# A change to a kernel

A Trainium2 kernel in raw Bass. Each change is traced through the code before it is run; then its result is given, and at the end why.

## The inputs

From the reference program:

~~~python
kernel_name = 'mk_vit_tower_postln_d4_tok_img1024_r4_0de6cd'
~~~

The reference program's inputs, by name, type and shape:

~~~text
x: float32 [32, 3, 96, 96]
L0_tok_W: float32 [256, 768]
L0_tok_b: float32 [256]
L0_tok_cls_token: float32 [1, 1, 256]
L0_tok_pos_embedding: float32 [1, 37, 256]
L0_attn_Wq: float32 [256, 256]
L0_attn_Wk: float32 [256, 256]
L0_attn_Wv: float32 [256, 256]
L0_attn_Wout: float32 [256, 256]
L0_attn_bout: float32 [256]
L0_ffn_Wr: float32 [256, 8]
L0_ffn_Wg: float32 [8, 256, 512]
L0_ffn_Wu: float32 [8, 256, 512]
L0_ffn_Wd: float32 [8, 512, 256]
L1_attn_splat_positions: float32 [64, 256]
L1_attn_splat_log_scales: float32 [64]
L1_attn_splat_amplitudes: float32 [64]
L1_attn_Wv: float32 [256, 256]
L1_attn_Wo: float32 [256, 256]
L1_ffn_w_gate: float32 [16, 256]
L1_ffn_w1_e: float32 [16, 128, 256]
L1_ffn_w3_e: float32 [16, 128, 256]
L1_ffn_w2_e: float32 [16, 256, 128]
L1_ffn_w1_s: float32 [256, 256]
L1_ffn_w3_s: float32 [256, 256]
L1_ffn_w2_s: float32 [256, 256]
L2_attn_Wq: float32 [256, 256]
L2_attn_Wk: float32 [256, 256]
L2_attn_Wv: float32 [256, 256]
L2_attn_Wf1: float32 [256, 32]
L2_attn_Wf2: float32 [32, 512]
L2_attn_Wg1: float32 [256, 32]
L2_attn_Wg2: float32 [32, 256]
L2_attn_Wo: float32 [256, 256]
L2_attn_norm_w: float32 [256]
L2_ffn_w_gate: int32 [768, 256]
L2_ffn_w_up: int32 [768, 256]
L2_ffn_w_down: int32 [256, 768]
L3_attn_Wqkv_w: float32 [768, 256]
L3_attn_Wqkv_b: float32 [768]
L3_attn_conv_w: float32 [256, 256, 3]
L3_attn_conv_b: float32 [256]
L3_attn_out_w: float32 [256, 256]
L3_attn_out_b: float32 [256]
L3_ffn_r1_w: float32 [128, 262]
L3_ffn_r1_b: float32 [128]
L3_ffn_r2_w: float32 [32, 128]
L3_ffn_w_up: float32 [32, 1024, 256]
L3_ffn_w_down: float32 [32, 256, 512]
L3_ffn_a_up: float32 [16, 256, 256]
L3_ffn_a_down: float32 [16, 256, 128]
~~~

## The kernel

This version passes the check below. Parts that the changes do not touch are left out, as marked.

~~~python
from contextlib import ExitStack
import numpy as np
import concourse.bass as bass
from concourse import mybir
F32 = mybir.dt.float32
I32 = mybir.dt.int32
U32 = mybir.dt.uint32
ALU = mybir.AluOpType
ACT = mybir.ActivationFunctionType
AX = mybir.AxisListType.X
LAYERS = 8
P = 128
B = 32
T = 37
SP = 64
D = 256
KD = D // P
NG = 4
GI = B // NG
GN = GI * T
NT = B * T
NP = B // 2
HEADS = 16
HD = 16
CP = T + 2
UNIT = 6 * P
RING = 4 * UNIT
AR = 19600
LEVELS = 6
LN_EPS = 1e-5
FFNS = {"L0": (8, 4), "L1": (18, 1), "L3": (16, 1)}
CONST = {}
def build_constants():
# ... lines 34 to 66 left out
    at = 0
# ... lines 68 to 76 left out
def bcast(ap, at, n):
    dims = list(ap.ap)
    return bass.AP(ap.tensor, ap.offset, dims[:at + 1] + [[0, n]] + dims[at + 1:])
def tower(nc, inp, out, scratch):
    ctx = ExitStack()
    with ctx:
        def sb(name, shape, dt=F32):
            return ctx.enter_context(nc.sbuf_tensor(name, shape, dt))
        def sem(name):
            return ctx.enter_context(nc.semaphore(name))
        hP = sb("hP", [P, KD, B, SP])
# ... lines 88 to 91 left out
        ring = sb("ring", [P, 2, RING])
        cst = sb("cst", [P, CONSTS.shape[1]])
        wA = sb("wA", [P, 6656])
        arena = sb("arena", [P, AR])
        zcol = sb("zcol", [P, 1])
        epscol = sb("epscol", [P, 1])
        PS = ctx.enter_context(nc.psum_tensor("PS", [P, 8, 512], F32))
        def const(name):
            at, n = CONST[name]
            return cst[:, at:at + n]
        ident = const("ident")
# ... lines 103 to 111 left out
        def hpair(k, p):
            return hP[:, k, 2 * p:2 * p + 2, :].rearrange("q a t -> q (a t)")
# ... lines 114 to 120 left out
        dve_step = sem("dve_step")
# ... lines 122 to 132 left out
        def dve_then(ins):
            steps["dve"] += 1
            ins.then_inc(dve_step, 1)
            nc.vector.wait_ge(dve_step, steps["dve"])
# ... lines 137 to 140 left out
        def block_before(eng, n):
            eng.wait_ge(h_ready, NG * (n + 1))
# ... lines 143 to 159 left out
        def ln_dve(layer):
            v = nc.vector
            for g in range(NG):
# ... lines 163 to 165 left out
                v.tensor_tensor(xc[:, :, sl], acc[:, :, sl], bcast(PS[:, g, 0:GN], 0, KD),
                                ALU.subtract).then_inc(xc_ready, 1)
# ... lines 168 to 175 left out
        def ln_act(layer):
            a = nc.scalar
            for g in range(NG):
                n = NG * layer + g + 1
                sl = slice(g * GN, (g + 1) * GN)
                a.wait_ge(xc_ready, n)
                a.activation(acc[:, :, sl], xc[:, :, sl], ACT.Square).then_inc(sq_ready, 1)
            for g in range(NG):
                n = NG * layer + g + 1
                sl = slice(g * GN, (g + 1) * GN)
                a.wait_ge(var_ready, n)
                ins = a.activation(rs[:, sl], PS[:, NG + g, 0:GN], ACT.Ln, bias=epscol[:, 0:1])
            act_then(ins)
# ... lines 189 to 194 stand in the diff
            pool = nc.gpsimd
            pool.memset(hP[:, :, :, :], 0.0).then_inc(pads_zeroed, 1)
            pool.memset(aT[:, :, :, :], 0.0).then_inc(pads_zeroed, 1)
            pool.memset(zcol[:, :], 0.0).then_inc(pads_zeroed, 1)
            pool.memset(epscol[:, :], LN_EPS).then_inc(pads_zeroed, 1)
        def start_engine(eng):
            eng.wait_ge(cst_loaded, 16)
            eng.wait_ge(pads_zeroed, 4)
        GT = GI * (T - 1)
# ... lines 204 to 210 left out
        def tok_sync():
            sp = nc.sync
            sp.dma_start(wA[:, 0:6 * D + 2 * (T + 2)], inp["tok_w"]).then_inc(wA_loaded, 16)
            for g in range(NG):
                sp.dma_start(tok_x[:, g].rearrange("q k n -> q (k n)"), inp["patches"][g]).then_inc(x_loaded[g], 16)
# ... lines 216 to 257 left out
                    ins = v.scalar_tensor_tensor(out=compact(acc[:, c, g * GN:(g + 1) * GN]),
                                                 in0=compact(PS[:, 2 * g + c, 0:GN]), scalar=bias[c],
                                                 in1=hgroup(c, g), op0=ALU.add, op1=ALU.add)
                ins.then_inc(res_ready, 1)
# ... lines 262 to 297 stand in the diff
                        if n >= 4:
                            pe.wait_ge(qk_evac, m * NQK + n - 3)
                        for k in range(KD):
                            mm = pe.matmul(PS[:, n % 4, 0:GN], w[:, k, c * P:(c + 1) * P], hgroup(k, g),
# ... lines 302 to 314 stand in the diff
            for g in range(NG):
                for dst, bias, scale in ((q_s, qbias, 0.25), (k_s, kbias, 1.0)):
                    for c in range(4):
                        a.wait_ge(qk_ready, m * NQK + n + 1)
                        a.activation(dst[:, c, g * GN:(g + 1) * GN], PS[:, n % 4, 0:GN], ACT.Identity,
                                     bias=bias[c], scale=scale).then_inc(qk_evac, 1)
# ... lines 321 to 489 stand in the diff
        a0_wk = w0(1024).rearrange("q (k n) -> q k n", k=2)
        a0_wv = w0(512).rearrange("q (k n) -> q k n", k=2)
        a0_wo = w0(512).rearrange("q (k n) -> q k n", k=2)
        a0_b = w0(2)
        def block0_loads():
            block_before(nc.sync, 0)
            nc.sync.dma_start(wA[:, 0:w0.at], inp["attn0"]).then_inc(wA_loaded, 16)
        def block0_pe():
# ... lines 498 to 501 left out
            project_pe(a0_wo, lambda pe: pe.wait_ge(aT_ready, NP))
# ... lines 503 to 530 left out
        FFN_STEP, FFN_OG, FFN_RING, FFN_CB, FFN_END = {}, {}, {}, {}, {}
# ... lines 532 to 541 left out
        def ffn_loop(eng, n, body, last=None):
# ... lines 543 to 546 left out
        def ffn_sync(n, wait_combine):
            sp = nc.sync
            E, U, w, r = FFN[n]
            S = 2 * NG * U
            def weights(i, s):
                if n > 1 or not isinstance(i, int):
                    before = FFN_STEP[n] if isinstance(i, int) else FFN_STEP[n] + i * S - S + (s + 1) * NG * U
                    sp.wait_ge(ffn_down, before)
                src = inp[w][bass.ds(2 * i + s, 1)].rearrange("a q n -> q (a n)")
                sp.dma_start(ring[:, s, 0:U * UNIT], src).then_inc(ring_full[s], 16)
            def combine(i, s):
                if not isinstance(i, int):
                    sp.wait_ge(ffn_out, FFN_OG[n] + i * 2 * NG - 2 * NG + (s + 1) * NG)
                row = scratch[r, bass.ds(2 * i + s, 1), :]
                sp.dma_start(cb[:, s, :], row.broadcast_to([P, NT])).then_inc(cb_full[s], 16)
            for s in range(2):
                weights(0, s)
            wait_combine(sp)
# ... lines 565 to 570 left out
        def ffn_pe(n, weights_ready=None):
            pe = nc.tensor
            U = FFN[n][1]
            order = ffn_order(n)
            S = len(order)
            def body(i, first):
                base = FFN_STEP[n] + i * S
                ogs = FFN_OG[n] + i * 2 * NG
                def out_product(x, step, ogs):
# ... lines 580 to 583 left out
                    for c in range(KD):
                        at = u * UNIT + 4 * P + c * P
# ... lines 586 to 588 left out
                for x, (s, g, u) in enumerate(order):
# ... lines 590 to 597 left out
                    for b in range(2):
                        for k in range(KD):
                            at = u * UNIT + (2 * b + k) * P
# ... lines 601 to 611 left out
        def ffn_act(n):
            a = nc.scalar
            order = ffn_order(n)
            def body(i, first):
                for x in range(len(order)):
# ... lines 617 to 620 left out
                    a.activation(sg[:, x % 2, :], PS[:, 2 * (x % 2), 0:GN], ACT.Silu).then_inc(ffn_sg, 1)
# ... lines 622 to 627 left out
        def ffn_dve(n):
# ... lines 629 to 631 left out
            S = len(order)
            v.wait_ge(acc_begun, (n + 1) // 2)
            def body(i, first):
# ... lines 635 to 641 left out
                def add_output(s, g, i, peeled):
# ... lines 643 to 647 left out
                    src = PS[:, 4 + 2 * (g % 2):6 + 2 * (g % 2), 0:GN]
                    if r is None:
                        if s:
                            v.wait_ge(ffn_acc, og - 3)
                        v.tensor_tensor(tmp[:, g % 2], src, acc[:, :, sl], ALU.add).then_inc(ffn_out, 1)
# ... lines 653 to 657 left out
                    v.tensor_tensor(tmp[:, g % 2], src, bcast(cb[:, s, sl], 0, KD), ALU.mult).then_inc(ffn_out, 1)
                    v.wait_ge(ffn_out, og + 1)
                    v.tensor_tensor(acc[:, :, sl], acc[:, :, sl], tmp[:, g % 2], ALU.add).then_inc(ffn_acc, 1)
                for x, (s, g, u) in enumerate(order):
                    hidden(x)
                    if u == 0:
                        if x:
                            add_output(*order[x - 1][:2], i, first)
                        elif not first:
                            add_output(1, NG - 1, i - 1, False)
# ... lines 668 to 675 stand in the diff
            v.memset(reset, 1.0).then_inc(dve_step, 1)
            steps["dve"] += 1
            for i in range(R):
# ... lines 679 to 681 left out
            thr = per(m8[:, :, k - 1], E)
# ... lines 683 to 686 left out
            dve_then(v.tensor_reduce(room, gt, AX, ALU.add))
            dve_then(v.tensor_scalar(room, room, -1.0, float(k), ALU.mult, ALU.add))
            dve_then(v.tensor_tensor(pre, pre, per(room, E), ALU.is_le))
# ... lines 690 to 721 left out
        def combine_dve(c, E):
            v = nc.vector
            v.wait_ge(combT_ready, c + 1)
            src = PS[0:E, 0:4, :].rearrange("q b (a t) -> q (b a) t", t=SP)[:, :, 0:T]
            v.tensor_copy(g_T[0:E].rearrange("q (a t) -> q a t", t=T), src).then_inc(combT_copied, 1)
# ... lines 727 to 732 left out
        def block1_sync():
            nc.sync.dma_start(gate_w[:, :], inp["gates"]).then_inc(gate_loaded, 16)
# ... lines 735 to 743 left out
        def block1_act():
# ... lines 745 to 747 left out
            a.activation(tile3(g_e, 8), tile3(g_e, 8), ACT.Exp).then_inc(gate_exp, 1)
            ffn_act(1)
            ln_act(1)
        def block1_dve():
# ... lines 752 to 758 left out
            v.tensor_tensor(e, lg, per(g_m8[:, :, 0], 8), ALU.subtract).then_inc(gate_shifted, 1)
# ... lines 760 to 763 left out
            v.tensor_tensor(c, c, per(g_rec[:, 0:16], 8), ALU.mult).then_inc(comb_ready, 1)
# ... lines 765 to 800 left out
        def block2_sync():
            nc.sync.wait_ge(h_ready, NG * 2)
            nc.sync.dma_start(wA[:, 0:w2.at - D - 2], inp["splat"]).then_inc(wA_loaded, 16)
            nc.sync.dma_start(sp_p[0:S2, :], inp["splat_side"]).then_inc(wA_loaded, 16)
        def block2_pe():
# ... lines 806 to 825 left out
            def turn(p):
                if p >= 2:
                    pe.wait_ge(sp_gt_ready, p - 1)
                pe.transpose(PS[:, p % 2, 0:S2], sp_g[0:S2, 2 * p:2 * p + 2, :].rearrange("q a t -> q (a t)"),
                             ident[0:S2, 0:S2]).then_inc(sp_t_ready, 1)
            def moments(p):
# ... lines 832 to 834 left out
                for i in range(2):
                    rws = slice(i * SP, i * SP + T)
                    mm = pe.matmul(PS[0:S2, 2 + i, 0:D], sp_gt[rws, p % 2, :], sp_v[rws, p, :], start=True, stop=True)
                mm.then_inc(sp_m_ready, 1)
            def outputs(p):
# ... lines 840 to 843 left out
                for i in range(2):
                    g = sp_g[0:S2, 2 * p + i, 0:T]
                    for c in range(KD):
                        at = (2 * c + i) * T
                        pe.matmul(PS[:, 4 + p % 2, at:at + T], sp_m[0:S2, p % 2, i, c * P:(c + 1) * P], g,
                                  start=True, stop=True)
                    at = (4 + i) * T
# ... lines 851 to 862 left out
        def block2_act():
# ... lines 864 to 870 left out
            a.activation(sp_col[0:S2, 0:1], sp_p[0:S2, D:D + 1], ACT.Exp).then_inc(sp_scale_ready, 1)
# ... lines 872 to 957 left out
        def block3_dve():
# ... lines 959 to 962 left out
            E = 16
# ... lines 964 to 1030 left out
        def block4_pe():
# ... lines 1032 to 1056 left out
            def pair(p):
# ... lines 1058 to 1066 left out
                for r in (0, 2, 1, 3):
                    if r % 2:
                        pe.wait_ge(row_tile_done, tile_count["n"] - 1)
                    for i in range(2):
                        for c in range(2):
                            tok = slice((2 * p + i) * T, (2 * p + i + 1) * T)
                            at = ((r % 2) * 2 + c) * T
# ... lines 1074 to 1099 left out
                for lv in range(LV):
# ... lines 1101 to 1105 left out
                    right = gs_L[:, lv % 2, :] if lv < LEVELS else gs_s[:, i4, :]
                    for i in range(2):
                        rws = slice(i * SP, i * SP + T)
# ... lines 1109 to 1118 left out
                for lv in range(LV):
                    if lv < LEVELS:
                        pe.wait_ge(gs_lf2, LEVELS * p + lv + 1)
                        pe.wait_ge(gs_qr, LEVELS * p + lv + 1)
                        left, right = gs_Lf[:, lv % 2], gs_qR[:, lv % 2]
                    else:
                        left, right = gs_sT, gs_qT
# ... lines 1126 to 1135 left out
                for i in range(2):
                    rws = slice(i * SP, i * SP + T)
# ... lines 1138 to 1152 left out
        def block4_act():
# ... lines 1154 to 1211 left out
            for p in range(NP):
                a.wait_ge(gs_ogt, p + 1)
                src = PS[:, p % 6, 0:D].rearrange("q (c i t) -> q c i t", c=2, i=2)
# ... lines 1215 to 1238 left out
        def block4_dve():
# ... lines 1240 to 1247 left out
            for p in range(NP):
# ... lines 1249 to 1258 left out
                def masked(lv):
# ... lines 1260 to 1264 left out
                    src = PS[:, 2:4, 0:4 * T].rearrange("q b (h t) -> q b h t", h=4)
# ... lines 1266 to 1270 left out
                for lv in range(LV):
                    v.wait_ge(gs_p1, LV * p + lv + 1)
                    src = PS[:, lv % 2, :]
                    if lv == 0:
                        v.tensor_tensor(gs_ok, src, gs_E[:, 0, :], ALU.mult).then_inc(gs_okm, 1)
                    elif lv < LEVELS:
                        v.tensor_tensor(gs_t, src, gs_E[:, lv % 2, :], ALU.mult).then_inc(gs_okm, 1)
                        v.wait_ge(gs_okm, LV * p + lv + 1)
                        dve_then(v.tensor_tensor(gs_ok, gs_ok, gs_t, ALU.add))
                    else:
                        v.tensor_tensor(gs_ok, gs_ok, src, ALU.add).then_inc(gs_okm, 1)
# ... lines 1282 to 1289 left out
                v.tensor_tensor(qv, ok, per(gs_col[:, 0:8], M), ALU.subtract).then_inc(gs_sub, 1)
# ... lines 1291 to 1293 left out
                v.tensor_tensor(qv, qv, per(gs_col[:, 16:24], M), ALU.mult).then_inc(gs_qv_ready, 1)
# ... lines 1295 to 1301 left out
                for lv in range(LV):
                    v.wait_ge(gs_p2, LV * p + lv + 1)
                    b = 2 + 2 * (lv % 2)
                    src = PS[:, b:b + 2, 0:4 * T].rearrange("q b (h t) -> q b h t", h=4)
                    m = bcast(bcast(const("lmask")[:, lv * T:(lv + 1) * T], 0, 4), 0, 2)
                    dst = gs_tB if lv else gs_B
                    v.tensor_tensor(dst.rearrange("q (b h) t -> q b h t", b=2), src, m, ALU.mult).then_inc(gs_bm, 1)
# ... lines 1309 to 1335 left out
        def block5_sync():
            nc.sync.wait_ge(ffn_down, FFN_STEP[5])
            for x in range(2):
                nc.sync.dma_start(ring[:, x, 0:QW].bitcast(I32), inp["ffn2"][:, x * QW:(x + 1) * QW]).then_inc(int_loaded, 16)
# ... lines 1340 to 1364 left out
        def block6_sync():
            nc.sync.wait_ge(h_ready, NG * 6)
            nc.sync.dma_start(wA[:, 0:w6.at - D], inp["attn3"]).then_inc(wA_loaded, 16)
            nc.sync.dma_start(a6_vb, inp["v_bias"].broadcast_to([P, D])).then_inc(wA_loaded, 16)
        def block6_pe():
# ... lines 1370 to 1374 left out
            pe.wait_ge(aT_ready, 2 * NP)
            n = 0
            for g in range(NG):
                for c in range(4):
                    if n >= 4:
                        pe.wait_ge(qk_evac, 2 * NQK + n - 3)
# ... lines 1381 to 1388 left out
            project_pe(a6_wo, lambda e: e.wait_ge(aT_ready, 3 * NP))
            ln_pe(6)
        def block6_act():
# ... lines 1392 to 1397 left out
            for n in range(16):
                g, c = n // 4, n % 4
                a.wait_ge(qk_ready, 2 * NQK + n + 1)
# ... lines 1401 to 1415 left out
        E7, CAP = 32, int(1.25 * NT / 32)
# ... lines 1417 to 1420 left out
        w7 = carve(wA, 6656)
# ... lines 1422 to 1427 left out
        X = r7(NTL * D).rearrange("q (i n) -> q i n", i=NTL)
# ... lines 1429 to 1431 left out
        def overlay():
            c = carve(arena, AR)
            c(front)
            return c
# ... lines 1436 to 1448 left out
        G8 = 8 * CAP
        pick = o3(NTL * G8).rearrange("q (i n) -> q i n", i=NTL)
        xe = o3(2 * E7 * CAP).rearrange("q (k n) -> q k n", k=2)
        ye = o3(16 * D).rearrange("q (p n) -> q p n", p=16)
        ex_sg, ex_h = [o3(2 * 4 * CAP).rearrange("q (s n) -> q s n", s=2) for _ in range(2)]
        place, wbc = [o3(2 * GN).rearrange("q (s n) -> q s n", s=2) for _ in range(2)]
        gwT = rs[0:16, :]
        router_dve, router_pe, router_act = sem("router_dve"), sem("router_pe"), sem("router_act")
        ROUTER = {name: n + 1 for names in (
            ("compact", "last_tile_zeroed", "squares", "stats", "stats_copied", "psum_zeroed", "shifted", "scores",
# ... lines 1459 to 1461 left out
        (r_x_ready, r_x_evac, r_h1p, r_h1, r_gw, r_gw_evac, gw_stored, pick_ready, xe_ready, xe_evac, ex_full0,
         ex_full1, ex_up, ex_sg_ready, ex_hid, ex_down, ex_out, pl_ready, wbc_ready, place_ready, sc_ready, sc_added,
         r_sl_used) = [sem("r_" + x) for x in (
             "x_ready", "x_evac", "hidden_ready", "gelu_ready", "group_ready", "group_evac", "group_stored",
# ... lines 1466 to 1475 stand in the diff
            sp.wait_ge(h_ready, NG * 7)
            for x in range(2):
                if x == 0:
                    sp.wait_ge(ffn_down, FFN_STEP[7])
                sp.dma_start(ring[:, x, :], inp["experts"][x]).then_inc(ex_full[x], 16)
            sp.wait_ge(h_ready, NG * 8)
# ... lines 1482 to 1493 stand in the diff
                sp.wait_ge(gw_stored, 16)
                sp.wait_ge(sc_added, NG)
            ffn_sync(7, combined)
        def flat(banks, rows_, n):
            return [(b, min(512, n - 512 * j)) for j, b in enumerate(banks)]
        def block7_pe():
# ... lines 1500 to 1502 left out
            for i, n in TILES:
                if i >= 8:
                    pe.wait_ge(r_x_evac, i - 7)
                for k in range(KD):
                    mm = pe.transpose(PS[0:n, i % 8, k * P:(k + 1) * P], xc[:, k, i * P:i * P + n], ident)
# ... lines 1508 to 1524 left out
            pe.wait_ge(router_dve, ROUTER["scores"])
# ... lines 1526 to 1534 left out
            for i, n in TILES:
                mm = pe.transpose(PS[0:n, 4, i * E7:(i + 1) * E7], slotT[0:E7, i * P:i * P + n], ident[0:E7, 0:E7])
            mm.then_inc(router_pe, 1)
            pe.wait_ge(r_gw_evac, NG)
            for q in range(4):
# ... lines 1540 to 1547 left out
                mm.then_inc(xe_ready, 1)
            pe.wait_ge(xe_evac, 4)
            def down(x, e):
                pe.wait_ge(ex_hid, e + 1)
# ... lines 1552 to 1578 stand in the diff
                def spread(q):
                    n = g * 16 + q
                    if n >= 2:
                        pe.wait_ge(place_ready, n - 1)
                    w = e2[0:E7, q * P:(q + 1) * P]
                    pe.matmul(PS[:, 2 * (q % 2), 0:GN], w, slotT[0:E7, sl], start=True, stop=True)
                    pe.matmul(PS[:, 2 * (q % 2) + 1, 0:GN], w, keptW[0:E7, sl], start=True,
                              stop=True).then_inc(pl_ready, 1)
                spread(0)
                for q in range(16):
# ... lines 1589 to 1593 left out
                    for c in range(KD):
                        mm = pe.matmul(PS[:, 4 + 2 * (g % 2) + c, 0:GN], ye[:, q, c * P:(c + 1) * P],
# ... lines 1596 to 1603 left out
        def block7_act():
            a = nc.scalar
            block_before(a, 7)
            for i, n in TILES:
# ... lines 1608 to 1610 left out
                a.activation(X[0:n, i, :], PS[0:n, i % 8, 0:D], ACT.Copy).then_inc(r_x_evac, 1)
# ... lines 1612 to 1615 left out
                a.activation(h1[:, g * GN:(g + 1) * GN], PS[:, 4 + g, 0:GN], ACT.Gelu, bias=r1b).then_inc(r_h1, 1)
            a.wait_ge(router_dve, ROUTER["shifted"])
            a.activation(small[0], small[0], ACT.Exp).then_inc(router_act, 1)
            for q in range(4):
# ... lines 1620 to 1631 stand in the diff
                if n >= 2:
                    a.wait_ge(place_ready, n - 1)
                a.activation(wbc[:, n % 2, :], PS[:, 2 * (n % 2) + 1, 0:GN], ACT.Copy).then_inc(wbc_ready, 1)
            ffn_act(7)
            ln_act(7)
        def block7_dve():
# ... lines 1638 to 1645 left out
            dve_then(v.tensor_reduce(stat[:, :, 0], X, AX, ALU.add))
# ... lines 1647 to 1674 left out
            v.tensor_tensor(pr, lg, per(c7[:, 0:NTL], E7), ALU.subtract).then_inc(router_dve, 1)
# ... lines 1676 to 1691 left out
            S = lambda x: x[0:E7]
# ... lines 1693 to 1722 left out
            v.tensor_copy(slot[:, 0:NTL - 1, :], PS[:, 4, 0:(NTL - 1) * E7].rearrange("q (i e) -> q i e", e=E7))
            dve_then(v.tensor_copy(slot[0:LASTN, NTL - 1, :], PS[0:LASTN, 4, (NTL - 1) * E7:NTL * E7]))
            v.memset(PS[:, 4, :], 0.0).then_inc(router_dve, 1)
            for q in range(4):
                if q:
                    v.wait_ge(xe_ready, q)
                for i in range(NTL):
                    ins = v.tensor_tensor(pick[:, i, :].rearrange("q (e c) -> q e c", c=CAP), bcast(const("iota"), 0, 8),
                                          per(slot[:, i, q * 8:(q + 1) * 8], CAP), ALU.is_equal)
# ... lines 1732 to 1762 stand in the diff
                    n = g * 16 + q
                    v.wait_ge(wbc_ready, n + 1)
                    if n >= 2:
# ... lines 1766 to 1770 left out
                    v.scalar_tensor_tensor(out=place[:, q % 2, :], in0=PS[:, 2 * (q % 2), 0:GN],
                                           scalar=const("slotno"), in1=wbc[:, q % 2, :], op0=ALU.is_equal,
                                           op1=ALU.mult).then_inc(place_ready, 1)
                v.wait_ge(sc_ready, g + 1)
                sl = slice(g * GN, (g + 1) * GN)
# ... lines 1776 to 1800 left out
        def finish_act():
            for i, n in TILES:
                nc.scalar.wait_ge(turned, i + 2)
                nc.scalar.activation(yout[0:n, i, :], PS[0:n, i % 8, 0:D], ACT.Copy).then_inc(y_ready, 1)
# ... lines 1805 to 1810 left out
        def _(sp):
# ... lines 1812 to 1823 left out
        def _(pool):
# ... lines 1825 to 1829 left out
        def _(pe):
# ... lines 1831 to 1842 left out
        def _(act):
# ... lines 1844 to 1854 left out
        def _(dve):
# ... lines 1856 to 1866 left out
def rows(w):
# ... lines 1868 to 1873 left out
def units(wg, wu, wd):
    e, _, f = wg.shape
# ... lines 1876 to 1880 left out
def lay_out(i):
# ... lines 1882 to 1912 left out
    down = t(i["L3_ffn_w_down"]).reshape(32, 4, P, D).transpose(0, 2, 1, 3).reshape(32, P, -1)
# ... lines 1914 to 1921 left out
def kernel(**inputs):
# ... lines 1923 to 1926 left out
    inp = {k[3:]: nc.dram_tensor(k, v.shape, mybir.dt.from_np(v.dtype), kind="ExternalInput").ap()
# ... lines 1928 to 1933 left out
~~~

## The check

Each version is built for the chip and then run in the instruction-level simulator with its race detector on. The run must end, and the outputs must be finite and agree with the reference within bounds. A version can fail by a data race, a semaphore race, a deadlock, NaN or inf, wrong values, a read of memory that it has not written, or a refusal by the build. The simulator fills memory that was never written with NaN and refuses most reads of bytes that still belong to an earlier tile.

## Change 1, to the kernel above

~~~diff
--- before.py
+++ after.py
@@ -189,6 +189,8 @@
             for g in range(NG):
                 sl = slice(g * GN, (g + 1) * GN)
                 a.activation(rs[:, sl], rs[:, sl], ACT.Exp, scale=-0.5).then_inc(rstd_ready, 1)
+        def per(ap, n):
+            return bass.AP(ap.tensor, ap.offset, list(ap.ap) + [[0, n]])
         def start_sync():
             nc.sync.dma_start(cst[:, :], inp["consts"]).then_inc(cst_loaded, 16)
         def start_pool():
@@ -262,36 +264,34 @@
         ma = carve(arena, AR)
         q_s = ma(4 * NT).rearrange("q (c n) -> q c n", c=4)
         k_s = ma(4 * NT).rearrange("q (c n) -> q c n", c=4)
-        v_s = ma(NP * HEADS * 17).rearrange("q (p h d) -> q p h d", p=NP, h=HEADS)
-        pt_s = ma(2 * 592).rearrange("q (s r n) -> q s r n", s=2, r=4)
-        dg_s = ma(2 * 592).rearrange("q (s r n) -> q s r n", s=2, r=4)
-        sm_s = ma(592).rearrange("q (r n) -> q r n", r=4)
-        st_s = ma(2 * 592).rearrange("q (s r n) -> q s r n", s=2, r=4)
+        v_s = ma((B + 1) * 8 * 17).rearrange("q (s h d) -> q s h d", s=B + 1, h=8)
+        p_s = ma(2 * HEADS * SP).rearrange("q (s h j) -> q s h j", s=2, h=HEADS)
+        pt_s = ma(2 * 8 * 2 * T).rearrange("q (s m i t) -> q s m i t", s=2, m=8, i=2)
         o_s = ma(2 * D).rearrange("q (s n) -> q s n", s=2)
-        mx2_s = ma(32).rearrange("q (s h) -> q s h", s=2)
-        rec_s = ma(16)
+        mx2_s = ma(2 * HEADS).rearrange("q (s h) -> q s h", s=2)
+        rec_s = ma(HEADS)
         qk_evac = sem("qk_evac")
         qk_ready = sem("qk_ready")
         v_ready = sem("v_ready")
         v_evac = sem("v_evac")
-        ones_set = sem("ones_set")
-        psum_set = sem("psum_set")
+        pads_set = sem("pads_set")
         s_ready = sem("s_ready")
         s_read = sem("s_read")
-        dg_ready = sem("dg_ready")
-        st_ready = sem("st_ready")
-        st_masked = sem("st_masked")
+        shifted = sem("shifted")
+        p_ready = sem("p_ready")
+        turned_ready = sem("turned_ready")
         pt_ready = sem("pt_ready")
         o_ready = sem("o_ready")
         on_ready = sem("on_ready")
         ot_ready = sem("ot_ready")
         aT_ready = sem("aT_ready")
-        NQK = 8 * NG
         row_tile_done = sem("row_tile_done")
         tile_count = {"n": 0}
+        NQK = 8 * NG
+        NV = B + 1
         def heads_pe(m, wq, wk, wv):
             pe = nc.tensor
-            n = 0
+            n, nv = 0, 0
             for g in range(NG):
                 for w in (wq, wk):
                     for c in range(4):
@@ -302,13 +302,20 @@
                                            start=(k == 0), stop=(k == KD - 1))
                         mm.then_inc(qk_ready, 1)
                         n += 1
-                for p in range(4 * g, 4 * g + 4):
-                    if p >= 4:
-                        pe.wait_ge(v_evac, m * NP + p - 3)
+                for _ in range(GI if g < NG - 1 else GI + 1):
+                    if nv >= 4:
+                        pe.wait_ge(v_evac, m * NV + nv - 3)
                     for k in range(KD):
-                        mm = pe.matmul(PS[:, 4 + p % 4, 0:D], hpair(k, p), wv[:, k, :],
-                                       start=(k == 0), stop=(k == KD - 1))
+                        if nv == 0:
+                            left, rws = hP[:, k, 0, :], slice(SP, P)
+                        elif nv == B:
+                            left, rws = hP[:, k, B - 1, :], slice(0, SP)
+                        else:
+                            left, rws = hP[:, k, nv - 1:nv + 1, :].rearrange("q a t -> q (a t)"), slice(0, P)
+                        mm = pe.matmul(PS[rws, 4 + nv % 4, 0:D], left, wv[:, k, :], start=(k == 0),
+                                       stop=(k == KD - 1))
                     mm.then_inc(v_ready, 1)
+                    nv += 1
         def heads_act(m, qbias, kbias):
             a = nc.scalar
             n = 0
@@ -321,169 +328,163 @@
                         n += 1
         def heads_dve(m, vbias):
             v = nc.vector
-            v.memset(v_s[:, :, :, 16:17], 1.0).then_inc(ones_set, 1)
-            for p in range(NP):
-                v.wait_ge(v_ready, m * NP + p + 1)
-                src = PS[:, 4 + p % 4, 0:D].rearrange("q (h d) -> q h d", h=HEADS)
-                if vbias is None:
-                    ins = v.tensor_copy(v_s[:, p, :, 0:16], src)
-                else:
-                    ins = v.tensor_tensor(v_s[:, p, :, 0:16], src, vbias.rearrange("q (h d) -> q h d", h=HEADS),
-                                          ALU.add)
+            v.memset(v_s[:, :, :, 16:17], 1.0)
+            v.memset(p_s[:, :, :, T:SP], 0.0).then_inc(pads_set, 1)
+            for nv in range(NV):
+                v.wait_ge(v_ready, m * NV + nv + 1)
+                for e in range(2):
+                    if (nv, e) in ((0, 0), (B, 1)):
+                        continue
+                    rws = slice(e * SP, (e + 1) * SP)
+                    mine = lambda x: x[rws].rearrange("q (c e r d) -> q c e r d", c=2, e=2, r=4)[:, :, e]
+                    src, dst = mine(PS[:, 4 + nv % 4, 0:D]), v_s[rws, nv, :, 0:16].rearrange("q (c r) d -> q c r d", c=2)
+                    if vbias is None:
+                        ins = v.tensor_copy(dst, src)
+                    else:
+                        ins = v.tensor_tensor(dst, src, mine(vbias), ALU.add)
                 ins.then_inc(v_evac, 1)
         def head(ap, h, img):
             return ap[32 * (h % 4):32 * (h % 4) + HD, h // 4, img * T:(img + 1) * T]
         def attend_pe(a, m):
             pe = nc.tensor
             pe.wait_ge(qk_evac, NQK * (m + 1) + (16 if a == 2 else 0))
-            pe.wait_ge(v_evac, NP * (m + 1))
-            pe.wait_ge(psum_set, a + 1)
-            def head_products(p, bank, left, right, fresh):
+            pe.wait_ge(v_evac, NV * (m + 1))
+            pe.wait_ge(pads_set, m + 1 + a + 1)
+            def scores(p, between=None):
+                n = a * NP + p
+                if p >= 2:
+                    pe.wait_ge(s_read, n - 1)
                 for r in (0, 2, 1, 3):
                     if r % 2:
                         pe.wait_ge(row_tile_done, tile_count["n"] - 1)
                     for i in range(2):
                         for c in range(4):
-                            at = (r % 2) * 148 + c * T
-                            mm = pe.matmul(PS[i * SP:i * SP + T, bank + r // 2, at:at + T],
-                                           head(left, 4 * c + r, 2 * p + i), head(right, 4 * c + r, 2 * p + i),
-                                           start=fresh, stop=True, skip_group_check=True)
-                    if r % 2 == 0:
+                            at = ((r % 2) * 4 + c) * T
+                            mm = pe.matmul(PS[i * SP:i * SP + T, 2 * (p % 2) + r // 2, at:at + T],
+                                           head(q_s, 4 * c + r, 2 * p + i), head(k_s, 4 * c + r, 2 * p + i),
+                                           start=True, stop=True)
+                    if r != 3:
                         mm.then_inc(row_tile_done, 1)
                         tile_count["n"] += 1
-                    if r == 1:
-                        mm.then_inc(row_tile_done, 1)
-                        tile_count["n"] += 1
-                return mm
-            def scores(p):
+                    if r == 2 and between:
+                        between()
+                mm.then_inc(s_ready, 1)
+            def turn_scores(p):
                 n = a * NP + p
-                if p >= 2:
-                    pe.wait_ge(s_read, n - 1)
-                head_products(p, 2 * (p % 2), q_s, k_s, True).then_inc(s_ready, 1)
-            def transposed(p):
-                n = a * NP + p
-                pe.wait_ge(dg_ready, n + 1)
+                pe.wait_ge(p_ready, n + 1)
                 if p:
-                    pe.wait_ge(st_masked if a else pt_ready, (n - NP if a else n))
-                for c in range(2):
-                    pe.matmul(PS[:, 4 + c, 0:8 * T], const("blk"),
-                              dg_s[:, p % 2, 2 * c:2 * c + 2, :].rearrange("q r n -> q (r n)"),
-                              start=True, stop=False, skip_group_check=True)
-                head_products(p, 4, k_s, q_s, False).then_inc(st_ready, 1)
+                    pe.wait_ge(pt_ready, n)
+                for x in range(8):
+                    mm = pe.transpose(PS[:, 4 + x // 4, (x % 4) * P:(x % 4 + 1) * P],
+                                      p_s[:, p % 2, 2 * x:2 * x + 2, :].rearrange("q h j -> q (h j)"), ident)
+                mm.then_inc(turned_ready, 1)
             def values(p):
                 n = a * NP + p
                 pe.wait_ge(pt_ready, n + 1)
                 if p:
                     pe.wait_ge(on_ready, n)
-                for i in range(2):
-                    for h in range(HEADS):
-                        rows = slice(i * SP, i * SP + T)
-                        mm = pe.matmul(PS[rows, 6, h * 17:(h + 1) * 17],
-                                       pt_s[rows, p % 2, h % 4, (h // 4) * T:(h // 4 + 1) * T], v_s[rows, p, h, :],
-                                       start=True, stop=True)
+                    pe.wait_ge(aT_ready, n)
+                for e in range(2):
+                    rows = slice(e * SP, e * SP + T)
+                    for i in range(2):
+                        for c2 in range(2):
+                            for r in range(4):
+                                at = (c2 * 4 + r) * 17
+                                mm = pe.matmul(PS[i * SP:i * SP + T, 6 + e, at:at + 17],
+                                               pt_s[rows, p % 2, 2 * r + c2, i, :],
+                                               v_s[rows, 2 * p + i - e + 1, c2 * 4 + r, :], start=True, stop=True)
                 mm.then_inc(o_ready, 1)
             def turn(p):
                 n = a * NP + p
                 pe.wait_ge(on_ready, n + 1)
-                if p:
-                    pe.wait_ge(aT_ready, n)
                 for c in range(KD):
-                    mm = pe.transpose(PS[:, 7, c * P:(c + 1) * P], o_s[:, p % 2, c * P:(c + 1) * P], ident)
+                    mm = pe.transpose(PS[:, 6, 256 + c * P:256 + (c + 1) * P], o_s[:, p % 2, c * P:(c + 1) * P],
+                                      ident)
                 mm.then_inc(ot_ready, 1)
             scores(0)
+            scores(1)
             for p in range(NP):
-                if p + 1 < NP:
-                    scores(p + 1)
-                if p:
-                    values(p - 1)
-                transposed(p)
-                if p:
-                    turn(p - 1)
-            values(NP - 1)
+                turn_scores(p)
+                before = (lambda: turn(p - 1)) if p else None
+                if p + 2 < NP:
+                    scores(p + 2, before)
+                elif before:
+                    before()
+                values(p)
             turn(NP - 1)
         def attend_dve(a, m):
             v = nc.vector
             v.wait_ge(qk_evac, NQK * (m + 1) + (16 if a == 2 else 0))
-            v.wait_ge(ones_set, m + 1)
-            v.wait_ge(v_evac, NP * (m + 1))
+            v.wait_ge(v_evac, NV * (m + 1))
             v.memset(PS[:, 0:4, :], 1.0)
-            v.memset(PS[:, 6, :], 1.0).then_inc(psum_set, 1)
-            v.wait_ge(psum_set, a + 1)
-            ident2 = const("i2")
-            def maxima(p):
+            v.memset(PS[:, 6:8, :], 1.0).then_inc(pads_set, 1)
+            v.wait_ge(pads_set, m + 1 + a + 1)
+            def shift(p):
                 n = a * NP + p
-                mx_s = mx2_s[:, p % 2]
+                src = PS[:, 2 * (p % 2):2 * (p % 2) + 2, 0:8 * T].rearrange("q b (h j) -> q b h j", h=8)
+                dst = p_s[:, p % 2, :, 0:T]
+                mx = mx2_s[:, p % 2]
                 v.wait_ge(s_ready, n + 1)
-                if n >= 2:
-                    v.wait_ge(dg_ready, n - 1)
-                src = PS[:, 2 * (p % 2):2 * (p % 2) + 2, 0:8 * T].rearrange("q b (h j) -> q b h j", h=8)
+                if p >= 2:
+                    v.wait_ge(shifted, n - 1)
+                    v.wait_ge(turned_ready, n - 1)
                 if a:
-                    v.tensor_tensor(sm_s.rearrange("q (b r) (c j) -> q b (r c) j", b=2, c=4), src,
+                    v.tensor_tensor(dst.rearrange("q (b h) j -> q b h j", b=2), src,
                                     bcast(bcast(const("negi"), 0, 8), 0, 2), ALU.add).then_inc(s_read, 1)
                     v.wait_ge(s_read, n + 1)
-                    dve_then(v.tensor_reduce(mx_s, sm_s.rearrange("q r (c j) -> q (r c) j", c=4), AX, ALU.max))
+                    dve_then(v.tensor_reduce(mx, dst, AX, ALU.max))
+                    v.tensor_tensor(dst, dst, per(mx, T), ALU.subtract).then_inc(shifted, 1)
                 else:
-                    ins = v.tensor_reduce(mx_s.rearrange("q (b h) -> q b h", b=2), src, AX, ALU.max)
-                    ins.then_inc(s_read, 1)
-                    v.wait_ge(s_read, n + 1)
-                if p >= 2:
-                    v.wait_ge(st_ready, n - 1)
-                mx = mx_s
-                v.scalar_tensor_tensor(
-                    out=dg_s[:, p % 2].rearrange("q r (c j) -> q (r c) j", c=4),
-                    in0=bass.AP(mx.tensor, mx.offset, list(mx.ap) + [[0, T]]), scalar=-1.0,
-                    in1=bcast(ident2, 0, HEADS), op0=ALU.mult, op1=ALU.mult).then_inc(dg_ready, 1)
-            def mask(p):
-                n = (a - 1) * NP + p
-                v.wait_ge(st_ready, a * NP + p + 1)
-                if p >= 2:
-                    v.wait_ge(pt_ready, a * NP + p - 1)
-                v.tensor_tensor(st_s[:, p % 2].rearrange("q (b r) (c j) -> q b (r c) j", b=2, c=4),
-                                PS[:, 4:6, 0:8 * T].rearrange("q b (h j) -> q b h j", h=8),
-                                bcast(bcast(const("negj"), 0, 8), 0, 2), ALU.add).then_inc(st_masked, 1)
+                    dve_then(v.tensor_reduce(mx.rearrange("q (b h) -> q b h", b=2), src, AX, ALU.max))
+                    v.tensor_tensor(dst.rearrange("q (b h) j -> q b h j", b=2), src,
+                                    per(mx.rearrange("q (b h) -> q b h", b=2), T),
+                                    ALU.subtract).then_inc(shifted, 1)
+                    v.wait_ge(shifted, n + 1)
+                    v.tensor_copy(rec_s[:, 0:1], mx[:, 0:1]).then_inc(s_read, 1)
             def normalize(p):
                 n = a * NP + p
                 v.wait_ge(o_ready, n + 1)
                 if n:
                     v.wait_ge(on_ready, n)
-                o = PS[:, 6, 0:HEADS * 17].rearrange("q (h d) -> q h d", h=HEADS)
-                dve_then(v.reciprocal(rec_s, o[:, :, 16]))
+                o = PS[:, 6:8, 0:8 * 17].rearrange("q e (h d) -> q e h d", h=8)
+                rec = rec_s.rearrange("q (e h) -> q e h", e=2)
+                dve_then(v.reciprocal(rec, o[:, :, :, 16]))
                 if p >= 2:
                     v.wait_ge(ot_ready, n - 1)
-                v.tensor_tensor(o_s[:, p % 2].rearrange("q (h d) -> q h d", h=HEADS), o[:, :, 0:16],
-                                bass.AP(rec_s.tensor, rec_s.offset, list(rec_s.ap) + [[0, 16]]),
-                                ALU.mult).then_inc(on_ready, 1)
-            maxima(0)
+                for e in range(2):
+                    out = o_s[:, p % 2].rearrange("q (c e r d) -> q c e r d", c=2, e=2, r=4)[:, :, e]
+                    ins = v.tensor_tensor(out, o[:, e, :, 0:16].rearrange("q (c r) d -> q c r d", c=2),
+                                          per(rec[:, e].rearrange("q (c r) -> q c r", c=2), 16), ALU.mult)
+                ins.then_inc(on_ready, 1)
+            shift(0)
+            shift(1)
             for p in range(NP):
-                if p + 1 < NP:
-                    maxima(p + 1)
-                if a:
-                    mask(p)
-                if p:
-                    normalize(p - 1)
-            normalize(NP - 1)
+                if p + 2 < NP:
+                    shift(p + 2)
+                normalize(p)
         def attend_act(a):
             s = nc.scalar
+            def exponent(p):
+                s.wait_ge(shifted, a * NP + p + 1)
+                s.activation(p_s[:, p % 2, :, 0:T], p_s[:, p % 2, :, 0:T], ACT.Exp).then_inc(p_ready, 1)
             def evacuate(p):
                 s.wait_ge(ot_ready, a * NP + p + 1)
-                src = PS[:, 7, 0:D].rearrange("q (c i t) -> q c i t", c=2, i=2)
+                src = PS[:, 6, 256:512].rearrange("q (c i t) -> q c i t", c=2, i=2)
                 for c in range(KD):
                     ins = s.activation(aT[:, c, 2 * p:2 * p + 2, 1:T + 1], src[:, c, :, 0:T], ACT.Copy)
                 ins.then_inc(aT_ready, 1)
+            exponent(0)
             for p in range(NP):
                 n = a * NP + p
-                if a:
-                    s.wait_ge(st_masked, n - NP + 1)
-                    src = st_s[:, p % 2].rearrange("q (b r) n -> q b (r n)", b=2)
-                else:
-                    s.wait_ge(st_ready, n + 1)
-                    src = PS[:, 4:6, 0:8 * T]
+                s.wait_ge(turned_ready, n + 1)
                 if p >= 2:
                     s.wait_ge(o_ready, n - 1)
-                dst = pt_s[:, p % 2].rearrange("q (b r) n -> q b (r n)", b=2)
-                s.activation(dst, src, ACT.Exp).then_inc(pt_ready, 1)
+                src = PS[:, 4:6, :].rearrange("q b (m i t) -> q (b m) i t", m=4, i=2)
+                s.activation(pt_s[:, p % 2], src[:, :, :, 0:T], ACT.Copy).then_inc(pt_ready, 1)
                 if p:
                     evacuate(p - 1)
+                if p + 1 < NP:
+                    exponent(p + 1)
             evacuate(NP - 1)
         w0 = carve(wA, 6656)
         a0_wq = w0(1024).rearrange("q (k n) -> q k n", k=2)
@@ -668,8 +669,6 @@
                 body.last = lambda: add_output(1, NG - 1, E // 2 - 1, False)
             ffn_loop(v, n, body)
             body.last()
-        def per(ap, n):
-            return bass.AP(ap.tensor, ap.offset, list(ap.ap) + [[0, n]])
         def choose_dve(vals, R, E, k, sel, work, reset, before=None):
             v = nc.vector
             m8, gt, eq, pre, room = work
@@ -1466,10 +1465,13 @@
              "pick_ready", "gathered", "gather_evac", "expert_loaded0", "expert_loaded1", "expert_up", "expert_gate",
              "expert_hidden", "expert_down", "expert_evac", "place_broadcast", "weight_evac", "place_ready",
              "scatter_ready", "scatter_added", "place_used")]
-        ex_full = [ex_full0, ex_full1]
+        ex_full = [ex_full0, ex_full1, sem("expert_loaded2"), sem("expert_loaded3")]
+        o4 = overlay()
+        ex_w = [ring[:, 0, :], ring[:, 1, :], w7(RING), o4(RING)]
+        NX = 4
         def ex_loop(eng, body):
             body(0, True)
-            with eng.Fori(1, E7 // 2) as i:
+            with eng.Fori(1, E7 // NX) as i:
                 body(i, False)
         def block7_sync():
             sp = nc.sync
@@ -1482,12 +1484,15 @@
             sp.dma_start(wA[:, 0:2 * P + E7 + 1], inp["router"]).then_inc(wA_loaded, 16)
             sp.dma_start(r1s[0:6, :], inp["router_stats"]).then_inc(wA_loaded, 16)
             sp.dma_start(e2[0:E7, :], inp["pairs"]).then_inc(wA_loaded, 16)
+            sp.dma_start(ex_w[2], inp["experts"][2]).then_inc(ex_full[2], 16)
             sp.wait_ge(r_gw_evac, 4)
             sp.dma_start(scratch[2, 0:16, :], gwT).then_inc(gw_stored, 16)
-            with sp.Fori(1, E7 // 2) as i:
-                for x in range(2):
-                    sp.wait_ge(ex_down, 2 * i + x - 1)
-                    sp.dma_start(ring[:, x, :], inp["experts"][bass.ds(2 * i + x, 1)].rearrange(
+            sp.wait_ge(xe_ready, 4)
+            sp.dma_start(ex_w[3], inp["experts"][3]).then_inc(ex_full[3], 16)
+            with sp.Fori(1, E7 // NX) as i:
+                for x in range(NX):
+                    sp.wait_ge(ex_down, NX * i + x + 1 - NX)
+                    sp.dma_start(ex_w[x], inp["experts"][bass.ds(NX * i + x, 1)].rearrange(
                         "a q n -> q (a n)")).then_inc(ex_full[x], 16)
             sp.wait_ge(ex_down, E7)
             def combined(sp):
@@ -1552,27 +1557,27 @@
                 if not isinstance(e, int) or e >= 2:
                     pe.wait_ge(ex_out, e - 1)
                 for j in range(4):
-                    mm = pe.matmul(PS[x * SP:x * SP + CAP, 4, 0:D], ex_h[:, x, j * CAP:(j + 1) * CAP],
-                                   ring[:, x, 2048 + j * D:2048 + (j + 1) * D], start=(j == 0), stop=(j == 3),
+                    mm = pe.matmul(PS[x % 2 * SP:x % 2 * SP + CAP, 4, 0:D], ex_h[:, x % 2, j * CAP:(j + 1) * CAP],
+                                   ex_w[x][:, 2048 + j * D:2048 + (j + 1) * D], start=(j == 0), stop=(j == 3),
                                    skip_group_check=True)
                 mm.then_inc(ex_down, 1)
             def body(i, first):
-                for x in range(2):
-                    e = 2 * i + x
+                for x in range(NX):
+                    e = NX * i + x
                     pe.wait_ge(ex_full[x], 16 * i + 16)
-                    if not first:
+                    if x >= 2 or not first:
                         pe.wait_ge(ex_hid, e - 1)
                     at = pe.snap(e * CAP) if not isinstance(e, int) else e * CAP
                     for j in range(8):
                         for k in range(KD):
-                            mm = pe.matmul(PS[:, 2 * x + j // 4, (j % 4) * CAP:(j % 4 + 1) * CAP],
-                                           ring[:, x, k * 1024 + j * P:k * 1024 + (j + 1) * P],
+                            mm = pe.matmul(PS[:, 2 * (x % 2) + j // 4, (j % 4) * CAP:(j % 4 + 1) * CAP],
+                                           ex_w[x][:, k * 1024 + j * P:k * 1024 + (j + 1) * P],
                                            xe[:, k, bass.ds(at, CAP)], start=(k == 0), stop=(k == 1))
                     mm.then_inc(ex_up, 1)
                     if x or not first:
-                        down(1 - x, e - 1)
+                        down((x - 1) % NX, e - 1)
             ex_loop(pe, body)
-            down(1, E7 - 1)
+            down(NX - 1, E7 - 1)
             pe.wait_ge(ex_out, E7)
             for g in range(NG):
                 sl = slice(g * GN, (g + 1) * GN)
@@ -1620,12 +1625,12 @@
                 a.wait_ge(xe_ready, q + 1)
                 a.activation(xe[:, :, q * G8:(q + 1) * G8], PS[:, 6:8, 0:G8], ACT.Copy).then_inc(xe_evac, 1)
             def body(i, first):
-                for x in range(2):
-                    e = 2 * i + x
+                for x in range(NX):
+                    e = NX * i + x
                     a.wait_ge(ex_up, e + 1)
-                    if not first:
+                    if x >= 2 or not first:
                         a.wait_ge(ex_hid, e - 1)
-                    a.activation(ex_sg[:, x, :], PS[:, 2 * x, 0:4 * CAP], ACT.Silu).then_inc(ex_sg_ready, 1)
+                    a.activation(ex_sg[:, x % 2, :], PS[:, 2 * (x % 2), 0:4 * CAP], ACT.Silu).then_inc(ex_sg_ready, 1)
             ex_loop(a, body)
             for n in range(NG * 16):
                 a.wait_ge(pl_ready, n + 1)
@@ -1732,31 +1737,25 @@
                 ins.then_inc(pick_ready, 1)
             v.wait_ge(router_dve, ROUTER["slots_copied"])
             ffn_begin_dve()
+            ye_flat = ye.rearrange("q p n -> q (p n)")
             def evacuate(x, e):
                 v.wait_ge(ex_down, e + 1)
-                rws = slice(x * SP, (x + 1) * SP)
-                q = e // 2 if isinstance(e, int) else None
-                v.tensor_copy(ye_row(rws, e, x), PS[rws, 4, 0:D]).then_inc(ex_out, 1)
-            def ye_row(rws, e, x):
-                if isinstance(e, int):
-                    return ye[rws, e // 2, :]
-                at = (e - x) * (D // 2)
-                return ye_flat[rws, bass.ds(at, D)]
-            ye_flat = ye.rearrange("q p n -> q (p n)")
+                rws = slice((x % 2) * SP, (x % 2 + 1) * SP)
+                at = (e - x % 2) * (D // 2)
+                dst = ye_flat[rws, at:at + D] if isinstance(e, int) else ye_flat[rws, bass.ds(at, D)]
+                v.tensor_copy(dst, PS[rws, 4, 0:D]).then_inc(ex_out, 1)
             def body(i, first):
-                for x in range(2):
-                    e = 2 * i + x
+                for x in range(NX):
+                    e = NX * i + x
                     v.wait_ge(ex_sg_ready, e + 1)
-                    if not first:
+                    if x >= 2 or not first:
                         v.wait_ge(ex_down, e - 1)
-                    v.tensor_tensor(ex_h[:, x, :], ex_sg[:, x, :], PS[:, 2 * x + 1, 0:4 * CAP],
+                    v.tensor_tensor(ex_h[:, x % 2, :], ex_sg[:, x % 2, :], PS[:, 2 * (x % 2) + 1, 0:4 * CAP],
                                     ALU.mult).then_inc(ex_hid, 1)
-                    if x:
-                        evacuate(0, e - 1)
-                    elif not first:
-                        evacuate(1, e - 1)
+                    if x or not first:
+                        evacuate((x - 1) % NX, e - 1)
             ex_loop(v, body)
-            evacuate(1, E7 - 1)
+            evacuate(NX - 1, E7 - 1)
             v.wait_ge(acc_begun, 4)
             for g in range(NG):
                 for q in range(16):
~~~

### Trace

1. Hunks in order.
   - `per` moves up and is now defined before its new users.
   - The arena carve changes: `v_s` has 33 slots, `p_s` is new, `pt_s` is reshaped, and `dg_s`, `sm_s`, `st_s` are gone. Semaphores `pads_set`, `shifted`, `p_ready`, `turned_ready` are new; `NV` = 33.
   - `heads_pe`: V products cover 33 shifted image pairs in banks 4-7.
   - `heads_dve`, `attend_pe`, `attend_dve`, `attend_act`: scores in banks 0-3, transposed probabilities in 4-5, outputs in 6-7, turned output in bank 6 columns 256-511.
   - Second `per` removed.
   - Experts: four weight buffers `ex_w`, `NX` = 4, two new semaphores, eight trips; SP, PE, ACT and DVE loops follow.

2. Arena sum, in floats: 4736 + 4736 + 33·8·17 = 4488, + 2·16·64 = 2048, + 1184 + 512 + 32 + 16 = 17752, below `AR = 19600`. This closes. The earlier lines of `w7` are left out, so its total with 3072 more cannot be formed.

3. V products. For nv = 0, `left` is image 0 and `PS[64:128, 4]` is written. For nv = 1, images 0 and 1 go to partitions 0-63 and 64-127 of bank 5. For nv = 32, image 31 goes to partitions 0-63. The loop makes 8+8+8+9 = 33. At nv = 4 the PE waits `v_evac` ≥ m·33+1, the evacuation of nv = 0. Slot s therefore holds image s-1 in the lower half and image s in the upper half. `values` reads slot `2 * p + i - e + 1`: e=0 gives image 2p+i and e=1 gives image 2p+i. The largest slot is 32, lower half, which is written. The skipped halves (0,0) and (32,1) are never read in columns 0-15.

4. Head order. A score of head 4c+r stands at bank r//2, index (r%2)·4+c, so its `p_s` index is 4r+c. Transposing pairs gives x = 2r + c//2 with half e = c%2. `values` reads `pt_s[rows, p % 2, 2 * r + c2, i, :]`, with c = 2·c2+e. The V index c2·4+r within half e is head 8·c2+4·e+r, the same head. `normalize` writes it through "(c e r d)" at e. The order agrees.

5. Unwritten bytes. `p_s` columns 37-63 are zeroed by the memset that increments `pads_set`; `exponent` and `shift` touch only 0:T. Score rows 37-63 come from `v.memset(PS[:, 0:4, :], 1.0)`, and bank 6-7 pad rows from the second memset. Reciprocals of pads are 1. `pads_set` counts: (a,m) = (0,0) needs 2 = one heads plus one attend; (1,1) needs 4 = two plus two; (2,1) needs 5. No number is missing, and DVE is strict FIFO, so the unmarked first memset is covered.

6. Do row tiles collide? In `scores`, r=0 and r=2 go to different banks. r=1 waits for count n-1, which covers r=0; r=3 covers r=2. Three increments a call match the old three. In `values`, each row half e has its own bank 6+e. The Trainium skill's page "PSUM — Partial Sum Buffer" forbids different row tiles in one bank at once; these keep apart. The full-height `turn` writes bank 6 only after `on_ready`, and the next `values` waits `aT_ready, n`.

7. Do two engines meet in a bank? Scores p+2 wait `s_read` ≥ n-1. For a = 0 that increment follows a DVE wait on `shifted`, so the PSUM read has ended. Banks 4-5: `turn_scores` waits `pt_ready, n`. Bank 6: evacuate(p-1) by ACT precedes values(p) through `aT_ready`, so it cannot meet normalize(p). For a = 2 the memset of 6-7 follows `qk_evac` +16, whose projections follow the wait `aT_ready, 2 * NP`. All closed.

8. Deadlock, first trips. PE issues scores(0), scores(1), then turn_scores(0), which needs `p_ready` 1 from exponent(0) after shift(0). scores(2) needs `s_read` 1. values(0) needs `pt_ready` 1, which ACT gives before exponent(1). DVE shift(2) needs `s_ready` 3 and `turned_ready` 1, both issued before values(0), then normalize(0). At p=1, scores(3) contains turn(0), needing `on_ready` 1; normalize(0) comes before shift(3) on DVE, so no cycle. ACT evacuate(0) needs `ot_ready` 1, given inside scores(3), and exponent(2) follows. A middle trip repeats this. At p=14 and 15 there is no shift and `before()` runs alone; turn(15) is last. It drains.

9. Buffer reuse. `p_s[p % 2]` is rewritten after `turned_ready, n - 1`, which is pair p-2. `pt_s` waits `o_ready, n - 1`; `o_s` waits `ot_ready, n - 1`. `mx` waits `shifted, n - 1`.

10. The odd instruction is `v.tensor_copy(rec_s[:, 0:1], mx[:, 0:1])`, which lends `rec_s` as scratch. Against the read of `rec_s` in normalize(p-1): shift(p+2) waits `s_ready`, and scores(p+2) contains turn(p-1), which waited for that normalize. Ordered. Against the following `reciprocal` of normalize(p): both are DVE writes, and neither `o_ready` nor `on_ready` depends on this copy. No semaphore stands between them. The skill's PSUM page calls VectorE's queue strict FIFO, and its VectorE page shows the stale hazard for a read after a write, not for two writes. No later read takes the copy's value: the multiply waits on the reciprocal by `dve_then`. The final bytes are right; whether the detector objects to a same-engine write pair is not settled by a printed line.

11. Operands. New DVE patterns have three free dimensions, as the old masked add did. The ACT copy of banks 4-5 has (b m) at an even 512-byte step and reduces to 16 runs of 37. V at output partition 64 with 64 columns is an aligned column tile. No GpSimd or DMA operand is in PSUM.

12. Experts, first trip: x = 0..3 are experts 0..3. PE waits `ex_full[x]` 16; for x=2 it waits `ex_hid` ≥ 1, freeing banks 0-1. `down((x - 1) % NX, e - 1)` uses half x%2 and `ex_w` of its own expert. Trip i=1: SP waits `ex_down` ≥ 4+x-3 = x+1, the down product of the expert in that buffer. Last trip i=7: expert 31 goes into buffer 3 after `ex_down` 28, then `down(3, 31)`. Four loads per trip give `ex_full[x]` = 16·(i+1), as awaited. One load is in flight per semaphore, because the refill waits for a consumer that waited for the full count.

13. DVE side: `at = (e - x % 2) * (D // 2)`. Expert 3 gives 2·128 = 256, column block 1, upper half; expert 30 gives 3840, block 15. Rows 46-63 of bank 4 still come from the zero memset.

14. New buffers. `ex_w[2]` is loaded after `h_ready` 32, beside other `w7` pieces carved earlier. `ex_w[3]` starts at the overlay front with 3072 floats, while `pick` is 10·368 = 3680. `sp.wait_ge(xe_ready, 4)` makes the last gather finish reading `pick`. Lines 1436 to 1448 are left out, so what `o3` holds before `pick` is not seen. The wait does not cycle: the gathers need no later SP load.

15. Weighing. Indexing, pads, banks and counts agree throughout. The riskiest new access is the write of `rec_s[:, 0:1]` beside the reciprocal. VectorE's FIFO closes it for values; a strict detector could still report a data race, and that is the first failure to expect if one comes. The second risk is the unseen part of the overlays. The forecast is a pass, with moderate confidence.

Verdict before the run: it passes the check (chance of passing: 60 in 100).

### Result

The version failed with a data race.

~~~text
RaceCondition: Single-core race (core 0)
WRITE(arena) without proper synchronization with prior op WRITE(arena) which is DVE instruction #97, but this WRITE is only synchronized with DVE instructions through #96.
Prior Instruction I-16160 : DVE TensorCopy wait:S[shifted]>=3 out=[dt.float32@arena_set+17736:[[19600, 128], [1, 1]]] in=[dt.float32@arena_set+17704:[[19600, 128], [1, 1]]]  update:S[s_read]++1
Current Instruction I-16162 : DVE Reciprocal wait:S[o_ready]>=1 out=[dt.float32@arena_set+17736:[[19600, 128], [1, 16]]] in=[dt.float32@PS_set+3088:[[4096, 128], [512, 2], [17, 8]]]  update:S[dve_step]++1
~~~

## Trying a fix

Step 10 named this pair and left the detector's view open. The prior write #97 is `v.tensor_copy(rec_s[:, 0:1], mx[:, 0:1])` of `shift(2)`; the current write, `Reciprocal` in `normalize(0)`, is synchronized only through #96. DVE must wait for the copy's `s_read` increment.

~~~diff
--- before.py
+++ after.py
@@ -442,4 +442,5 @@
                     v.wait_ge(shifted, n + 1)
                     v.tensor_copy(rec_s[:, 0:1], mx[:, 0:1]).then_inc(s_read, 1)
+                    v.wait_ge(s_read, n + 1)
             def normalize(p):
                 n = a * NP + p
~~~

After `shift(p)`, `s_read` stands at n + 1, so the wait is met by the copy just issued and needs no other engine: no deadlock is added. Every later write of `rec_s` then follows a finished copy, as in the branch for a > 0. The failure came early, so later attention rounds and the expert buffers `ex_w`, whose overlays rest partly on left-out lines, may still hide a fault. A pass is likelier than not. Chance of passing: 73 in 100.

The patched version passed the check.

The pass confirms that waiting for the copy clears the race; the patched version was not run on a chip. It cures the fault and keeps the whole change. "DVE must wait" is too strong: another target for the copy would also keep the two writes apart. The branch for a > 0 has no such copy; there the same wait stands after the masked add. The feared fault in the overlays, partly a guess at left-out lines, did not show.

## Why change 1 failed

For the race detector, two VectorE writes to the same bytes need a wait or an explicit drain between them that shows the first complete. The message itself points to it: order counts only as far as the later write is synchronized, here through #96.

Before the change `reciprocal` was the only writer of `rec_s`, guarded across pairs by `on_ready`, and for a = 0 `s_read` rose on the reduction itself, with no copy.

Harm on a chip is open: the Trainium skill's measured VectorE hazard is a stale read after an unwaited write.

The trace in hindsight. Step 10 is the false step in its reasoning: it found the exact pair and noted "No semaphore stands between them", then answered "The final bytes are right" from strict FIFO. Queue order is issue order; that the earlier write also lands first was assumed. Had the copy landed last, the multiply could have read a maximum in place of the first reciprocal.

The printed code showed the convention: `v.wait_ge(on_ready, n)` guards the reuse of `rec_s` across pairs, and `v.wait_ge(shifted, n - 1)` that of `mx`. Both guard reuse within one engine, and no such wait stood between the new copy and the `reciprocal` that follows it.

Step 15 repeated the inference ("VectorE's FIFO closes it for values"); it named this as the first failure to expect, yet forecast a pass.

Step 2's arena sum, step 7's reading of `s_read` and the trips of step 8 hold, and the patched version relies on them.

To carry over. When a change borrows a live scratch buffer for a dummy write on VectorE, check that the next write to those bytes on the same engine comes after an explicit VectorE drain or after a wait that shows the dummy write complete, on a semaphore raised by it, by a later VectorE op, or by an engine that itself waited for one of them; queue order alone does not satisfy the race detector.
